# A change to a kernel

A Trainium2 kernel in Tile for eight cores. Each change is traced through the code before it is run; then its result is given, and at the end why.

## The inputs

From the reference program:

~~~python
kernel_name = 'mk_prb_d2_jaxref_r8_1374e3'
~~~

The reference program's inputs, by name, type and shape, before any split over the cores:

~~~text
L0_attn_x: bfloat16 [32, 256, 128]
L0_attn_W_qkv: bfloat16 [128, 384]
L0_attn_W_out: bfloat16 [128, 128]
L0_ffn_router_w: bfloat16 [64, 128]
L0_ffn_e_bias: bfloat16 [64]
L0_ffn_Wg: bfloat16 [64, 128, 64]
L0_ffn_Wu: bfloat16 [64, 128, 64]
L0_ffn_Wd: bfloat16 [64, 64, 128]
L0_ffn_SWg: bfloat16 [128, 128]
L0_ffn_SWu: bfloat16 [128, 128]
L0_ffn_SWd: bfloat16 [128, 128]
L1_attn_Wq: bfloat16 [128, 128]
L1_attn_bq: bfloat16 [128]
L1_attn_Wk: bfloat16 [128, 128]
L1_attn_bk: bfloat16 [128]
L1_attn_Wv: bfloat16 [128, 128]
L1_attn_bv: bfloat16 [128]
L1_attn_Wm1: bfloat16 [256, 128]
L1_attn_bm1: bfloat16 [128]
L1_attn_Wm2: bfloat16 [128, 128]
L1_attn_bm2: bfloat16 [128]
L1_attn_Wo: bfloat16 [256, 128]
L1_attn_bo: bfloat16 [128]
L1_ffn_gate_w: bfloat16 [8, 128]
L1_ffn_w1: bfloat16 [8, 256, 128]
L1_ffn_w2: bfloat16 [8, 128, 256]
L1_ffn_w3: bfloat16 [8, 256, 128]
~~~

## The kernel

This version passes the check below.

~~~python
import contextlib
import numpy as np
import ml_dtypes
import concourse.bass as bass
import concourse.tile as tile
from concourse import mybir
BF = mybir.dt.bfloat16
HF = mybir.dt.float16
I32 = mybir.dt.int32
U16 = mybir.dt.uint16
F32 = mybir.dt.float32
ACT = mybir.ActivationFunctionType
ALU = mybir.AluOpType
AX = mybir.AxisListType
def input_shard_spec():
    eight = (("core_a", "core_b", "hbm"), None, None)
    return {"L0_attn_x": eight, "L0_ffn_Wg": eight, "L0_ffn_Wu": eight, "L0_ffn_Wd": eight,
            "L1_ffn_w1": eight, "L1_ffn_w2": eight, "L1_ffn_w3": eight}
def _constants():
    P = np.arange(128)
    ident = np.eye(128, dtype=np.float32)
    blk = (P[:, None] // 8 == P[None, :] // 8).astype(np.float32)
    M2 = np.arange(256)
    caus = np.concatenate([np.where(M2[None, :] > 2 * P[:, None] + a, -1e30, 0.0) for a in range(2)], 1).astype(np.float32)
    inv = (1.0 / 500000.0 ** (np.arange(0, 8, 2, dtype=np.float32) / 8)).astype(np.float32)
    t = np.arange(256, dtype=np.float32)
    fr = t[:, None] * inv[None, :]
    emb = np.concatenate([fr, fr], -1)
    cos, sin = np.cos(emb), np.sin(emb)
    sc = 8.0 ** -0.5
    order = np.concatenate([2 * P, 2 * P + 1])
    cosq = np.tile(cos[order].T, (16, 1)) * sc
    sinq = np.tile(sin[order].T, (16, 1)) * sc
    ctk = cos.reshape(128, 16)
    stk = sin.reshape(128, 16)
    blkc = (P[:, None] // 8 == np.arange(16)[None, :]).astype(np.float32)
    cat = np.concatenate([ident, blk, blkc, cosq, sinq, ctk, stk], 1).astype(np.float16)
    E = np.arange(64)
    same = (E[:, None] % 2 == E[None, :] % 2).astype(np.float32)
    lower = same * (E[None, :] < E[:, None])
    rows = E[None, :].repeat(64, 0)
    cols = np.stack([32.0 * E, 64.0 * (E // 2), E % 2], 1)
    sort = np.concatenate([same, lower, cols, rows], 1).astype(np.float16)
    return np.concatenate([ident, caus], 1).astype(ml_dtypes.bfloat16), cat, sort
def kernel(tc, ins, outs):
    nc = tc.nc
    V, S, G, T, SY = nc.vector, nc.scalar, nc.gpsimd, nc.tensor, nc.sync
    out = outs[0]
    cb_np, ch_np, cs_np = _constants()
    constb = nc.inline_tensor(cb_np, name="kconstb")
    consth = nc.inline_tensor(ch_np, name="kconsth")
    consts_ = nc.inline_tensor(cs_np, name="kconsts")
    NCONST = ch_np.shape[1]
    coef_dr = nc.dram_tensor("coef_dr", [2, 64, 512], HF)
    gate_dr = nc.dram_tensor("gate_dr", [8, 1024], HF)
    ET = mybir.EngineType
    MAIN = 20
    CH = 4
    NQ = 6
    with (
        tc.tile_pool(name="w", bufs=1) as wp,
        tc.tile_pool(name="a", bufs=1) as ap_,
        tc.tile_pool(name="r", bufs=2) as rp,
        tc.tile_pool(name="r4", bufs=7) as r4,
        tc.tile_pool(name="cbp", bufs=7) as cbp,
        tc.tile_pool(name="sgp", bufs=4) as sgp,
        tc.tile_pool(name="bp", bufs=3) as bp,
        tc.tile_pool(name="ps", bufs=6, space=bass.MemoryType.PSUM) as pp,
        tc.tile_pool(name="pa", bufs=1, space=bass.MemoryType.PSUM) as pa,
    ):
        cnt = [0]
        def ps(shape=(128, 512), dt=F32):
            cnt[0] += 1
            return pp.tile(list(shape), dt, tag="ps", name=f"ps{cnt[0]}")
        def st(pool, shape, dt=HF, name=None, tag=None):
            cnt[0] += 1
            kw = {"tag": tag} if tag else {}
            return pool.tile(list(shape), dt, name=name or f"t{cnt[0]}", **kw)
        S.preload_act_table_set("natural_log_exp_and_others")
        x_sb = st(wp, [128, 8, 128], BF, name="x_sb")
        xr = ins["L0_attn_x"][:, :, :].rearrange("b (p h) d -> p b (h d)", p=128)
        cbf = st(wp, [128, 640], BF, name="cbf")
        rw_sb = st(wp, [64, 128], BF, name="rw_sb")
        eb_sb = st(wp, [128, 64], BF, name="eb_sb")
        ebc = st(wp, [64, 1], BF, name="ebc")
        csr = st(wp, [64, cs_np.shape[1]], name="csr")
        wqkv = st(wp, [128, 384], BF, name="wqkv")
        cst = st(wp, [128, NCONST], name="cst")
        SY.dma_start(out=x_sb[:, 0:4, :].rearrange("p (b h) d -> p b (h d)", b=2), in_=xr[:, 0:2, :])
        S.dma_start(out=ebc[:], in_=ins["L0_ffn_e_bias"][:].unsqueeze(1))
        SY.dma_start(out=rw_sb[:], in_=ins["L0_ffn_router_w"][:, :])
        S.dma_start(out=cbf[:, 0:128], in_=constb[:, 0:128])
        SY.dma_start(out=eb_sb[:], in_=ins["L0_ffn_e_bias"][:].unsqueeze(0).to_broadcast([128, 64]))
        S.dma_start(out=csr[:], in_=consts_[:, :])
        SY.dma_start(out=x_sb[:, 4:8, :].rearrange("p (b h) d -> p b (h d)", b=2), in_=xr[:, 2:4, :])
        swg, swu, swd = (st(wp, [128, 128], BF, name=n) for n in ("swg", "swu", "swd"))
        wout = st(wp, [128, 128], BF, name="wout")
        wg, wu = (st(bp, [128, 64, 64], BF, tag="big", name=n) for n in ("wg", "wu"))
        wd = st(bp, [128, 32, 128], BF, tag="big", name="wd")
        wsh = [st(wp, [128, 512], BF, name=f"wsh{k}", tag=f"wsh{k}") for k in range(3)]
        bcol = st(wp, [128, 4], BF, name="bcol")
        bo_sb = st(wp, [1, 128], BF, name="bo_sb")
        gw_sb = st(wp, [8, 128], BF, name="gw_sb")
        sq = {}
        for n in ("Wq", "Wk", "Wv", "Wm2"):
            sq[n] = st(wp, [128, 128], BF, name=n)
        for n in ("Wm1", "Wo"):
            sq[n] = st(wp, [128, 2, 128], BF, name=n)
        def mid_loads():
            SY.dma_start(out=swg[:], in_=ins["L0_ffn_SWg"][:, :])
            SY.dma_start(out=swu[:], in_=ins["L0_ffn_SWu"][:, :])
            SY.dma_start(out=swd[:], in_=ins["L0_ffn_SWd"][:, :])
            SY.dma_start(out=wout[:], in_=ins["L0_attn_W_out"][:, :])
        def late_loads():
            SY.dma_start(out=cbf[:, 128:640], in_=constb[:, 128:640])
            SY.dma_start(out=gw_sb[:], in_=ins["L1_ffn_gate_w"][:, :])
            for n in ("Wq", "Wk", "Wv", "Wm2"):
                SY.dma_start(out=sq[n][:], in_=ins["L1_attn_" + n][:, :])
            for n in ("Wm1", "Wo"):
                SY.dma_start(out=sq[n][:], in_=ins["L1_attn_" + n][:, :].rearrange("(a p) d -> p a d", p=128))
            for j, n in enumerate(("bq", "bv", "bm1", "bm2")):
                SY.dma_start(out=bcol[:, j:j + 1], in_=ins["L1_attn_" + n][:].unsqueeze(1))
            SY.dma_start(out=bo_sb[:], in_=ins["L1_attn_bo"][:].unsqueeze(0))
        l1rs = st(wp, [128, 1536], BF, name="l1rs", tag="l1rs")
        l1raw = l1rs[:, 0:768].rearrange("p (k f) -> p k f", k=3)
        l1sh = l1rs[:, 768:1536]
        l1w = st(wp, [128, 8, 768], BF, name="l1w")
        def l1_loads():
            for k, n in enumerate(("w1", "w3")):
                SY.dma_start(out=l1raw[:, k, :], in_=ins["L1_ffn_" + n][0, :, :].rearrange("(p a) d -> p (a d)", a=2))
            SY.dma_start(out=l1raw[:, 2, :], in_=ins["L1_ffn_w2"][0, :, :])
        def l1_transpose():
            p = ps((128, 6, 128), BF)
            for q in range(6):
                k, aa = q // 2, q % 2
                T.transpose(p[:, q, :], l1raw[:, k, 128 * aa:128 * aa + 128] if k < 2 else l1raw[:, 2, aa::2], ident)
            S.copy(l1sh, p[:].rearrange("p q f -> p (q f)"))
        def l1_gather():
            with tc.collective(replica_groups=[list(range(8))], shared_outs=[l1w[:]], sems=1) as cc:
                (recv,) = cc.sems
                cc.remote_dma_broadcast_einops(l1w[:], l1sh, remote_sem=recv, repeat="R p f -> S p R f")
                cc.wait_inc(recv, 16, acquire=[l1w[:]])
        def l1_w(e, k, aa):
            return l1w[:, e, 256 * k + 128 * aa:256 * k + 128 * aa + 128]
        ident = cbf[:, 0:128]
        caus = cbf[:, 128:640]
        idh = cst[:, 0:128]
        blkc = cst[:, 128:272]
        cosq = cst[:, 272:528]
        sinq = cst[:, 528:784]
        ctk = cst[:, 784:800].rearrange("p (a j) -> p a j", a=2)
        stk = cst[:, 800:816].rearrange("p (a j) -> p a j", a=2)
        same, lower = csr[:, 0:64], csr[:, 64:128]
        ecol, dcol, parc = csr[:, 128:129], csr[:, 129:130], csr[:, 130:131]
        iota64 = csr[:, 131:195]
        def load_shards():
            for k, n in enumerate(("Wg", "Wu")):
                SY.dma_start(out=wsh[k][:].rearrange("p (e i) -> p e i", e=8), in_=ins["L0_ffn_" + n][:, :, :].rearrange("e h i -> h e i"))
            SY.dma_start(out=wsh[2][:].rearrange("p (s h) -> p s h", s=4), in_=ins["L0_ffn_Wd"][:, :, :].rearrange("(s b) i h -> (b i) s h", b=2))
            SY.dma_start(out=cst[:], in_=consth[:, :])
            SY.dma_start(out=wqkv[:], in_=ins["L0_attn_W_qkv"][:, :])
        def gather_weights(k):
            full = (wg, wu, wd)[k][:].rearrange("p a b -> p (a b)").rearrange("p (r f) -> p r f", r=8)
            with tc.collective(replica_groups=[list(range(8))], shared_outs=[full], sems=1) as cc:
                (recv,) = cc.sems
                cc.remote_dma_broadcast_einops(full, wsh[k][:], remote_sem=recv, repeat="R p f -> S p R f")
                cc.wait_inc(recv, 16, acquire=[full])
        load_shards()
        for k in range(3):
            gather_weights(k)
        accs = [pa.tile([128, 4, 128], F32, name=f"acc{z}") for z in range(2)]
        zrow = st(wp, [1, 640], BF, name="zrow")
        G.memset(zrow[:], 0.0)
        ones1 = st(wp, [1, 128], name="ones1")
        G.memset(ones1[:], 1.0)
        onec = st(wp, [128, 1], name="onec")
        G.memset(onec[:], 1.0)
        epsc = st(wp, [128, 4], F32, name="epsc")
        G.memset(epsc[:, 2:3], -1e-6)
        G.memset(epsc[:, 3:4], 1e-6)
        G.memset(epsc[:, 0:1], 1e-5)
        G.memset(epsc[:, 1:2], -1.0)
        def accmm(i, lhsT, rhs):
            return T.matmul(accs[i // 4][:, i % 4, :], lhsT, rhs, start=False, stop=True, skip_group_check=True)
        for hb in range(2):
            T.matmul(accs[hb][:], zrow[:, 512:640], zrow[:, 0:512], start=True, stop=True, skip_group_check=True)
        rst = st(ap_, [64, 6], F32, name="rst")
        rmv = st(ap_, [64, 2], F32, name="rmv")
        V.bn_stats(rst[:], rw_sb[:])
        V.bn_aggr(rmv[:], rst[:])
        rwh, rwl = st(ap_, [64, 128], BF, name="rwh"), st(ap_, [64, 128], BF, name="rwl")
        V.tensor_scalar(rwh[:], rw_sb[:], rmv[:, 0:1], None, ALU.subtract)
        V.scalar_tensor_tensor(rwl[:], rw_sb[:], rmv[:, 0:1], rwh[:], ALU.subtract, ALU.subtract)
        p = ps((128, 2, 64), BF)
        T.transpose(p[:, 0, :], rwh[:], ident[0:64, 0:64])
        T.transpose(p[:, 1, :], rwl[:], ident[0:64, 0:64])
        rwT = st(ap_, [128, 2, 64], BF, name="rwT")
        S.copy(rwT[:], p[:])
        stt = st(ap_, [128, 8, 6], F32, name="bst")
        mv = st(ap_, [128, 8, 2], F32, name="mv")
        rstd = st(ap_, [128, 8], F32, name="rstd")
        lnv = st(ap_, [128, 8], F32, name="lnv")
        nmr = st(ap_, [128, 8], F32, name="nmr")
        nrs = st(ap_, [128, 8], F32, name="nrs")
        xn = st(ap_, [128, 8, 128], name="xn")
        xT = st(ap_, [128, 8, 128], BF, name="xT")
        xnT = st(ap_, [128, 1024], name="xnT")
        for hb in range(2):
            i4 = slice(4 * hb, 4 * hb + 4)
            p = ps((128, 4, 128), BF)
            for i in range(4 * hb, 4 * hb + 4):
                T.transpose(p[:, i - 4 * hb, :], x_sb[:, i, :], ident)
            S.copy(xT[:, i4, :], p[:])
        plog = ps((128, 8, 64))
        def ln0a(hb):
            i4 = slice(4 * hb, 4 * hb + 4)
            R4 = range(4 * hb, 4 * hb + 4)
            for i in R4:
                V.bn_stats(stt[:, i, :], x_sb[:, i, :])
            for i in R4:
                V.bn_aggr(mv[:, i, :], stt[:, i:i + 1, :])
            S.activation(lnv[:, i4], mv[:, i4, 1], ACT.Ln, bias=epsc[:, 0:1])
            S.activation(rstd[:, i4], lnv[:, i4], ACT.Exp, scale=-0.5)
            V.tensor_scalar(nrs[:, i4], rstd[:, i4], -1.0, None, ALU.mult)
            for i in R4:
                for j in range(2):
                    T.matmul(plog[:, i, :], xT[:, i, :], rwT[:, j, :], start=(j == 0), stop=(j == 1))
        def ln0b(hb, act):
            i4 = slice(4 * hb, 4 * hb + 4)
            R4 = range(4 * hb, 4 * hb + 4)
            V.tensor_tensor(nmr[:, i4], nrs[:, i4], mv[:, i4, 0], ALU.mult)
            for i in R4:
                if i % 4 < act:
                    S.activation(xn[:, i, :], x_sb[:, i, :], ACT.Identity, bias=nmr[:, i:i + 1], scale=rstd[:, i:i + 1])
                else:
                    V.tensor_scalar(xn[:, i, :], x_sb[:, i, :], mv[:, i, 0:1], rstd[:, i:i + 1], ALU.subtract, ALU.mult)
            p = ps((128, 4, 128), HF)
            for i in R4:
                T.transpose(p[:, i - 4 * hb, :], xn[:, i, :], idh)
            S.copy(xnT[:, 512 * hb:512 * hb + 512], p[:].rearrange("p a b -> p (a b)"))
        perm = idx = rrow = None
        def rank_experts():
            nonlocal perm, idx, rrow
            ebf = st(wp, [64, 1], F32, name="ebf")
            V.tensor_copy(ebf[:], ebc[:])
            parf = st(wp, [64, 1], F32, name="parf")
            V.tensor_copy(parf[:], parc)
            rk = st(wp, [64, 2], F32, name="rk")
            tmpr = st(wp, [64, 2, 64], name="tmpr")
            V.scalar_tensor_tensor(tmpr[:, 0, :], eb_sb[0:64, :], ebf[:], same, ALU.is_gt, ALU.mult, accum_out=rk[:, 0:1])
            V.scalar_tensor_tensor(tmpr[:, 1, :], eb_sb[0:64, :], ebf[:], lower, ALU.is_equal, ALU.mult, accum_out=rk[:, 1:2])
            rank = st(wp, [64, 1], F32, name="rank")
            V.tensor_tensor(rank[:], rk[:, 0:1], rk[:, 1:2], ALU.add)
            slotv = st(wp, [64, 1], F32, name="slotv")
            V.scalar_tensor_tensor(slotv[:], rank[:], 2.0, parf[:], ALU.mult, ALU.add)
            rank1 = st(wp, [64, 1], name="rank1")
            V.tensor_scalar(rank1[:], rank[:], 1.0, None, ALU.add)
            perm = st(wp, [64, 64], name="perm")
            V.tensor_scalar(perm[:], iota64, slotv[:], None, ALU.is_equal)
            yield
            pg_ = st(wp, [64, 4, 8, 16], name="pg_")
            V.tensor_copy(pg_[:], perm[:].rearrange("p (c j) -> p c j", c=4).unsqueeze(2).to_broadcast([64, 4, 8, 16]))
            pd_ = st(wp, [64, 2, 2, 4, 16], name="pd_")
            for b in range(2):
                V.tensor_copy(pd_[:, :, b, :, :], perm[:].rearrange("p (k s b) -> p k s b", k=2, b=2)[:, :, :, b].unsqueeze(2).to_broadcast([64, 2, 4, 16]))
            pidx = ps((128, 6))
            for c in range(4):
                T.matmul(pidx[:, c:c + 1], pg_[:, c, :, :].rearrange("p g j -> p (g j)"), ecol, start=True, stop=True)
            for c in range(2):
                T.matmul(pidx[:, 4 + c:5 + c], pd_[:, c, :, :, :].rearrange("p b g j -> p (b g j)"), dcol, start=True, stop=True)
            prow = ps((1, 64))
            T.matmul(prow[:], rank1[:], idh[0:64, 0:64], start=True, stop=True)
            yield
            idx = st(wp, [128, 4, 2], U16, name="idx")
            V.tensor_copy(idx[:, 0:2, :].rearrange("p a b -> p (a b)"), pidx[:, 0:4])
            V.tensor_copy(idx[:, 2:4, 0], pidx[:, 4:6])
            V.tensor_scalar(idx[:, 2:4, 1], pidx[:, 4:6], 32.0, None, ALU.add)
            rrow = st(wp, [1, 64], F32, name="rrow")
            V.tensor_copy(rrow[:], prow[:])
            yield
        ws = [[None] * 2 for _ in range(3)]
        def sort_weights(k, q):
            raw = (wg, wu, wd)[k]
            t = st(wp, [128, 32, 64], BF, name=f"ws{k}{q}")
            ws[k][q] = t
            r_ = raw[:].bitcast(F32)
            if k == 2:
                r_ = r_.rearrange("p s (q d) -> p (s q) d", q=2)
            G.indirect_copy(t[:].bitcast(F32), r_, idx[:, (2 if k == 2 else 0) + q, :], True)
        def pair_w(s):
            q, j = s // 16, s % 16
            return (ws[0][q][:, 2 * j:2 * j + 2, :].rearrange("p a b -> p (a b)"),
                    ws[1][q][:, 2 * j:2 * j + 2, :].rearrange("p a b -> p (a b)"),
                    ws[2][q][:].rearrange("p (q s) d -> p s q d", q=2)[:, j, :, :])
        coefs, coefTs, kreg = [], [None, None], [None, None]
        def router(hb):
            i4 = slice(4 * hb, 4 * hb + 4)
            sc = st(rp, [128, 4, 64], F32, tag="sc")
            for j in range(4):
                S.activation(sc[:, j, :], plog[:, 4 * hb + j, :], ACT.Exp, scale=nrs[:, 4 * hb + j:4 * hb + j + 1])
            S.activation(sc[:], sc[:], ACT.Ln, bias=1.0)
            S.activation(sc[:], sc[:], ACT.Exp, scale=-1.0)
            yield
            sfc = st(rp, [128, 4, 64], F32, tag="sfc")
            V.tensor_tensor(sfc[:], sc[:], eb_sb[:].unsqueeze(1).to_broadcast([128, 4, 64]), ALU.add)
            yield
            sv = sfc[:].rearrange("p t (g k) -> p (t g) k", k=8)
            h4, l4 = st(rp, [128, 32, 4], F32, tag="h4"), st(rp, [128, 32, 4], F32, tag="l4")
            V.tensor_tensor(h4[:], sv[:, :, 0:4], sv[:, :, 4:8], ALU.max)
            yield
            V.tensor_tensor(l4[:], sv[:, :, 0:4], sv[:, :, 4:8], ALU.min)
            yield
            h2, l2 = st(rp, [128, 32, 2], F32, tag="rh2"), st(rp, [128, 32, 2], F32, tag="rl2")
            V.tensor_tensor(h2[:], h4[:, :, 0:2], h4[:, :, 2:4], ALU.min)
            yield
            V.tensor_tensor(l2[:], l4[:, :, 0:2], l4[:, :, 2:4], ALU.max)
            yield
            V.tensor_tensor(l2[:], l2[:], h2[:], ALU.max)
            yield
            V.tensor_tensor(h2[:], h4[:, :, 0:2], h4[:, :, 2:4], ALU.max)
            yield
            g1, g2 = st(rp, [128, 32], F32, tag="g1"), st(rp, [128, 32], F32, tag="g2")
            V.tensor_tensor(g1[:], h2[:, :, 0], h2[:, :, 1], ALU.min)
            yield
            V.tensor_tensor(g2[:], l2[:, :, 0], l2[:, :, 1], ALU.max)
            yield
            V.tensor_tensor(g2[:], g2[:], g1[:], ALU.max)
            yield
            V.tensor_tensor(g1[:], h2[:, :, 0], h2[:, :, 1], ALU.max)
            yield
            gs = st(rp, [128, 4, 8], F32, tag="gs")
            V.tensor_tensor(gs[:].rearrange("p t g -> p (t g)"), g1[:], g2[:], ALU.add)
            yield
            gm8 = st(rp, [128, 4, 8], F32, tag="gm8")
            for j in range(4):
                V.max(gm8[:, j, :], gs[:, j, :])
            yield
            gmask = st(rp, [128, 32], F32, tag="gmask")
            V.tensor_tensor(gmask[:].rearrange("p (t g) -> p t g", g=8), gs[:], gm8[:, :, 3:4].to_broadcast([128, 4, 8]), ALU.is_ge)
            yield
            V.tensor_tensor(sv, sv, gmask[:].unsqueeze(2).to_broadcast([128, 32, 8]), ALU.mult)
            yield
            em8 = st(rp, [128, 4, 8], F32, tag="em8")
            rep = st(rp, [128, 4, 64], F32, tag="rep")
            ssum = st(rp, [128, 4], F32, tag="ssum")
            for j in range(4):
                V.max(em8[:, j, :], sfc[:, j, :])
            yield
            for j in range(4):
                V.match_replace(rep[:, j, :], em8[:, j, :], sfc[:, j, :], -1e30)
            yield
            for j in range(4):
                V.scalar_tensor_tensor(sc[:, j, :], rep[:, j, :], -1e29, sc[:, j, :], ALU.is_le, ALU.mult, accum_out=ssum[:, j:j + 1])
            yield
            V.tensor_scalar(ssum[:], ssum[:], 1e-20, 0.4, ALU.add, ALU.mult)
            yield
            V.reciprocal(ssum[:], ssum[:])
            yield
            coef = st(rp, [128, 4, 64], tag="coef")
            V.tensor_tensor(coef[:], sc[:], ssum[:].unsqueeze(2).to_broadcast([128, 4, 64]), ALU.mult)
            yield
            p = ps((64, 4, 128), HF)
            for j in range(4):
                T.transpose(p[:, j, :], coef[:, j, :], idh)
            pk = ps((1, 64))
            for j in range(4):
                T.matmul(pk[:], onec[:], coef[:, j, :], start=(j == 0), stop=(j == 3))
            ct = st(ap_, [64, 512], name=f"coefT{hb}")
            S.copy(ct[:], p[:].rearrange("p a b -> p (a b)"))
            coefTs[hb] = ct
            kv_ = st(rp, [1, 64], F32, tag="kv_")
            V.scalar_tensor_tensor(kv_[:], pk[:], 0.0, rrow[:], ALU.is_gt, ALU.mult)
            km = st(rp, [1, 1], F32, tag="km")
            V.tensor_reduce(km[:], kv_[:], AX.X, ALU.max)
            ki = st(ap_, [1, 1], I32, name=f"ki{hb}")
            V.tensor_copy(ki[:], km[:])
            kreg[hb] = ki
            yield
        cbt = {}
        def cb_view(hb, s):
            return cbt[(hb, s // CH)][:, s % CH, :]
        def cb_load(eng, hb, c0, n, dst):
            for b in range(2):
                src = coef_dr[hb, :, :].rearrange("(s b) t -> b s t", b=2)[b, c0:c0 + n, :].unsqueeze(0).to_broadcast([64, n, 512])
                eng.dma_start(out=dst[64 * b:64 * b + 64, 0:n, :], in_=src)
        def coef_dma(hb):
            p = ps((64, 512))
            T.matmul(p[:], perm[:], coefTs[hb][:], start=True, stop=True)
            cs_ = st(ap_, [64, 512], name=f"coefS{hb}")
            S.copy(cs_[:], p[:])
            SY.dma_start(out=coef_dr[hb, :, :], in_=cs_[:])
        def cb_main(hb, lo, hi):
            for c in range(lo, hi):
                t = cbt[(hb, c)] = st(cbp, [128, CH, 512], tag="cb", name=f"cb{hb}{c}")
                cb_load(SY, hb, CH * c, CH, t)
        wrot = st(ap_, [128, 256], BF, name="wrot")
        a = wrot[:].rearrange("p (h j) -> p h j", j=8)
        bsrc = wqkv[:, 0:256].rearrange("p (h j) -> p h j", j=8)
        G.tensor_scalar(a[:, :, 0:4], bsrc[:, :, 4:8], -1.0, None, ALU.mult)
        G.tensor_copy(a[:, :, 4:8], bsrc[:, :, 0:4])
        kf = st(ap_, [128, 2, 8, 128], name="kf")
        vo = st(ap_, [128, 8, 144], name="vo")
        G.memset(vo[:, :, 128:144], 1.0)
        qf = st(ap_, [128, 2, 1024], name="qf")
        lastexp = [None]
        def feat(fe, fr, u1, u2, tags):
            x0 = st(rp, [128, 512], tag=tags[0])
            V.tensor_tensor(x0[:], u1[:], u2[:], ALU.add)
            xm = st(rp, [128, 512], tag=tags[1])
            V.tensor_scalar(xm[:], x0[:], 0.0, None, ALU.min)
            lastexp[0] = S.activation(fe, xm[:], ACT.Exp)
            S.activation(fr, x0[:], ACT.Relu)
        def attn0(hb):
            i4 = slice(4 * hb, 4 * hb + 4)
            pk, pkr, pv = ps((128, 4, 128)), ps((128, 4, 128)), ps((128, 4, 128))
            for j in range(4):
                i = 4 * hb + j
                lt = xnT[:, 128 * i:128 * i + 128]
                T.matmul(pk[:, j, :], lt, wqkv[:, 128:256], start=True, stop=True)
                T.matmul(pkr[:, j, :], lt, wrot[:, 128:256], start=True, stop=True)
                T.matmul(pv[:, j, :], lt, wqkv[:, 256:384], start=True, stop=True)
            S.copy(vo[:, i4, 0:128], pv[:])
            pq, pqr = ps(), ps()
            T.matmul(pq[:], wqkv[:, 0:128], xnT[:, 512 * hb:512 * hb + 512], start=True, stop=True)
            T.matmul(pqr[:], wrot[:, 0:128], xnT[:, 512 * hb:512 * hb + 512], start=True, stop=True)
            q16 = [st(r4, [128, 512], tag="h") for _ in range(2)]
            S.copy(q16[0][:], pq[:])
            S.copy(q16[1][:], pqr[:])
            yield
            t1, t2 = st(rp, [128, 512], tag="rt1"), st(rp, [128, 512], tag="rt2")
            for tt, pz, tb in ((t1, pk, ctk), (t2, pkr, stk)):
                for b2 in range(2):
                    V.tensor_tensor(
                        tt[:, 256 * b2:256 * b2 + 256].rearrange("p (a h j) -> p a h j", a=2, j=8),
                        pz[:, 2 * b2:2 * b2 + 2, :].rearrange("p a (h j) -> p a h j", j=8),
                        tb.unsqueeze(2).to_broadcast([128, 2, 16, 8]), ALU.mult)
            yield
            feat(*(kf[:, z, i4, :].rearrange("p a b -> p (a b)") for z in range(2)), t1, t2, ("rx0", "rex"))
            t1, t2 = st(rp, [128, 512], tag="rt1"), st(rp, [128, 512], tag="rt2")
            for tt, pz, tb in ((t1, q16[0][:], cosq), (t2, q16[1][:], sinq)):
                V.tensor_tensor(tt[:].rearrange("p (b t) -> p b t", b=2), pz.rearrange("p (b t) -> p b t", b=2),
                                tb.unsqueeze(1).to_broadcast([128, 2, 256]), ALU.mult)
            yield
            feat(*(qf[:, z, 512 * hb:512 * hb + 512] for z in range(2)), t1, t2, ("u16", "onT"))
            yield
        def attn0_tail(hb):
            pkv = ps((128, 2, 144))
            for b2 in range(2):
                for j in range(4):
                    i = 4 * hb + 2 * b2 + j // 2
                    T.matmul(pkv[:, b2, :], kf[:, j % 2, i, :], vo[:, i, :], start=(j == 0), stop=(j == 3))
            kvm = st(rp, [128, 2, 144], tag="kvm")
            V.tensor_tensor(kvm[:], pkv[:], blkc.unsqueeze(1).to_broadcast([128, 2, 144]), ALU.mult)
            yield
            yield
            pn, pd = ps((128, 4, 128)), ps((128, 4, 16))
            for dst, cols in ((pd, slice(128, 144)), (pn, slice(0, 128))):
                for j in range(4):
                    for z in range(2):
                        qs = qf[:, z, 512 * hb + 128 * j:512 * hb + 128 * j + 128]
                        T.matmul(dst[:, j, :], qs, kvm[:, j // 2, cols], start=(z == 0), stop=(z == 1))
            dm = st(rp, [128, 4, 16], F32, tag="dm")
            V.tensor_scalar(dm[:], pd[:], 1e-6, None, ALU.max)
            V.reciprocal(dm[:], dm[:])
            yield
            on = st(rp, [128, 4, 128], tag="on")
            V.tensor_tensor(on[:].rearrange("p a (h j) -> p a h j", j=8), pn[:].rearrange("p a (h j) -> p a h j", j=8),
                            dm[:].unsqueeze(3).to_broadcast([128, 4, 16, 8]), ALU.mult)
            yield
            yield
            p = ps((128, 4, 128), HF)
            for j in range(4):
                T.transpose(p[:, j, :], on[:, j, :], idh)
            onT = st(rp, [128, 4, 128], tag="onT")
            S.copy(onT[:], p[:])
            yield
            yield
            for j in range(4):
                accmm(4 * hb + j, onT[:, j, :], wout[:])
            yield
        mulc = [0]
        lastmm, lastb, lastcm, lastsilu = [None], [None], [None], [None]
        def behind(last, f):
            if last[0] is None:
                f()
            else:
                with tc.issue_after(last[0]):
                    f()
        def mul_eng(frac):
            mulc[0] += frac
            if mulc[0] >= 1:
                mulc[0] -= 1
                return G
            return V
        class Unit:
            def __init__(self, w, rhs, base, cbv=None, frac=0.0, nat=False, pre=None, ev=False):
                self.w, self.rhs, self.base, self.cbv, self.frac, self.nat, self.pre, self.ev = w, rhs, base, cbv, frac, nat, pre, ev
            def a1(self):
                if self.pre:
                    self.pre()
                lg, lu, self.wd = self.w()
                rg, ru = self.rhs()
                pg, pu = ps(), ps()
                T.matmul(pg[:], lg, rg, start=True, stop=True)
                lastmm[0] = T.matmul(pu[:], lu, ru, start=True, stop=True).ins
                sg = st(sgp, [128, 512], tag="sg")
                lastsilu[0] = S.activation(sg[:], pg[:], ACT.Silu).ins
                if self.ev:
                    u16 = st(rp, [128, 512], tag="u16")
                    S.copy(u16[:], pu[:])
                    pu = u16
                self.pu, self.sg = pu, sg
            def a2(self):
                self.h = st(r4, [128, 512], tag="h")
                V.tensor_tensor(self.h[:], self.pu[:], self.sg[:], ALU.mult)
            def a3(self):
                if self.cbv is not None:
                    h2_ = st(r4, [128, 512], tag="h2")
                    eng = mul_eng(self.frac)
                    m = eng.tensor_tensor(h2_[:], self.h[:], self.cbv(), ALU.mult)
                    if eng is V:
                        lastcm[0] = m.ins
                    self.h = h2_
            def b(self):
                lastb[0] = unit_b(self.h, self.wd, self.base, self.nat)
        def unit_b(h, wdn, base, nat=False):
            for j in range(4):
                c0 = 256 * (j // 2) + j % 2
                m = accmm(base + j, h[:, c0:256 * (j // 2) + 256:2] if nat else h[:, 128 * j:128 * j + 128], wdn)
            return m.ins
        def xh(hb):
            return xnT[:, 512 * hb:512 * hb + 512]
        def shared0(hb):
            return Unit(lambda: (swg[:], swu[:], swd[:]), lambda: (xh(hb), xh(hb)), 4 * hb)
        def routed0(hb, s, cbv, frac, ev=False):
            return Unit(lambda: pair_w(s), lambda: (xh(hb), xh(hb)), 4 * hb, cbv, frac, ev=ev)
        def step(fillers):
            while fillers:
                try:
                    hp = fillers[0].__name__ in ("ln1", "gate")
                    with tc.high_priority() if hp else contextlib.nullcontext():
                        with contextlib.ExitStack() as order:
                            for last in (lastmm, lastsilu):
                                if last[0] is not None:
                                    order.enter_context(tc.issue_after(last[0]))
                            next(fillers[0])
                    return
                except StopIteration:
                    fillers.pop(0)
        def drain(fillers):
            while fillers:
                step(fillers)
        carry, npipe = [], [0]
        def pipe(unit, pend, lag=5):
            pend.append(unit)
            if pend[-1]:
                behind(lastb, pend[-1].a1)
            if len(pend) > 1 and pend[-2]:
                behind(lastcm, pend[-2].a2)
            if len(pend) > 2 and pend[-3]:
                pend[-3].a3()
            while len(pend) > lag:
                u = pend.pop(0)
                if u:
                    u.b()
        def run_units(units, fillers=(), rest=True, flush=True, pend=None, first=False):
            pend = carry if pend is None else pend
            lists = [f if isinstance(f, list) else [f] for f in fillers]
            lastmm[0] = lastb[0] = lastcm[0] = lastsilu[0] = None
            for u in units:
                if first:
                    for f in lists:
                        step(f)
                npipe[0] += first
                pipe(u, pend, 4 if npipe[0] > 20 else 5)
                if not first:
                    for f in lists:
                        step(f)
            if flush:
                while any(pend):
                    pipe(None, pend)
                    for f in lists:
                        step(f)
                pend.clear()
            if rest:
                for f in lists:
                    drain(f)
        cxx = st(wp, [128, CH, 512], name="cxx")
        sgx, hx = (st(wp, [128, 512], name=n, tag=t) for n, t in (("sgx", "wsh0"), ("hx", "wsh1")))
        def chunks(hb):
            n = kreg[hb]
            K = nc.values_load(n[0:1, 0:1], min_val=0, max_val=32, engines=[ET.PE, ET.Activation, ET.DVE, ET.Pool])
            pgx, pux = ps(), ps()
            def extra(c0):
                if c0 >= 32:
                    return
                with tc.If(K > c0):
                    cb_load(G, hb, c0, CH, cxx)
                    for s in range(c0, c0 + CH):
                        lg, lu, ld = pair_w(s)
                        T.matmul(pgx[:], lg, xh(hb), start=True, stop=True)
                        T.matmul(pux[:], lu, xh(hb), start=True, stop=True)
                        S.activation(sgx[:], pgx[:], ACT.Silu)
                        V.tensor_tensor(hx[:], pux[:], sgx[:], ALU.mult)
                        V.tensor_tensor(hx[:], hx[:], cxx[:, s - c0, :], ALU.mult)
                        unit_b(hx, ld, 4 * hb)
                    extra(c0 + CH)
            extra(MAIN)
        sqT = fold = bqk = bm1f = bh = bl = gwT = None
        def prep_small():
            nonlocal sqT, fold, bqk, bm1f, bh, bl, gwT
            p = ps((128, 4, 128), BF)
            for j, n in enumerate(("Wq", "Wk", "Wv", "Wm2")):
                T.transpose(p[:, j, :], sq[n][:], ident)
            yield
            sqT = st(wp, [128, 4, 128], BF, name="sqT")
            S.copy(sqT[:], p[:])
            p = ps((128, 4, 128))
            T.matmul(p[:, 0, :], sqT[:, 0, :], sqT[:, 1, :], start=True, stop=True)
            T.matmul(p[:, 1, :], sqT[:, 2, :], sq["Wo"][:, 1, :], start=True, stop=True)
            T.matmul(p[:, 2, :], sqT[:, 3, :], sq["Wo"][:, 0, :], start=True, stop=True)
            T.matmul(p[:, 3, 0:1], sqT[:, 1, :], bcol[:, 0:1], start=True, stop=True)
            yield
            fold = st(wp, [128, 3, 128], name="fold")
            S.copy(fold[:, 0:2, :], p[:, 0:2, :])
            S.mul(fold[:, 2, :], p[:, 2, :], 0.25)
            bqk = st(wp, [128, 1], F32, name="bqk")
            V.tensor_copy(bqk[:], p[:, 3, 0:1])
            bm1f = st(wp, [128, 1], F32, name="bm1f")
            V.tensor_copy(bm1f[:], bcol[:, 2:3])
            p = ps((1, 128))
            T.matmul(p[:], bcol[:, 3:4], sq["Wo"][:, 0, :], start=True, stop=False)
            T.matmul(p[:], bcol[:, 1:2], sq["Wo"][:, 1, :], start=False, stop=False)
            T.matmul(p[:], ones1[:, 0:1], bo_sb[:], start=False, stop=True)
            bh, bl = st(wp, [1, 128], name="bh"), st(wp, [1, 128], name="bl")
            V.tensor_copy(bh[:], p[:])
            V.tensor_tensor(bl[:], p[:], bh[:], ALU.subtract)
            p = ps((128, 8), BF)
            T.transpose(p[:], gw_sb[:], ident[0:8, 0:8])
            gwT = st(wp, [128, 8], BF, name="gwT")
            V.tensor_copy(gwT[:], p[:])
            yield
        x1T = st(ap_, [128, 4, 260], name="x1T")
        G.memset(x1T[:, :, 0:4], 0.0)
        xn1 = st(ap_, [128, 8, 128], name="xn1")
        mhalf = st(wp, [128, 4], F32, name="mhalf")
        G.memset(mhalf[:], -0.5)
        def x1tile(i):
            return x1T[:, i // 2, 4 + i % 2:260:2]
        def x1half(hb, w=0):
            return x1T[:, 2 * hb:2 * hb + 2, 4 - w:260 - w]
        def ln1(hb):
            acc = accs[hb]
            st1 = st(rp, [128, 4, 6], F32, tag="st1")
            mv1 = st(rp, [128, 4, 2], F32, tag="mv1")
            for i in range(4):
                V.bn_stats(st1[:, i, :], acc[:, i, :])
            for i in range(4):
                V.bn_aggr(mv1[:, i, :], st1[:, i:i + 1, :])
            ve = st(rp, [128, 4], F32, tag="ve")
            V.tensor_scalar(ve[:], mv1[:, :, 1], 1e-5, None, ALU.add)
            ngm = st(rp, [128, 4], F32, tag="ngm")
            V.tensor_scalar(ngm[:], mv1[:, :, 0], -1.0, None, ALU.mult)
            rs1 = st(rp, [128, 4], F32, tag="rs1")
            G.tensor_tensor(rs1[:], ve[:], mhalf[:], ALU.pow)
            nb1 = st(rp, [128, 4], F32, tag="nb1")
            G.tensor_tensor(nb1[:], ngm[:], rs1[:], ALU.mult)
            yield
            yield
            yield
            for i in range(4):
                o = xn1[:, 4 * hb + i, :]
                if i < 2:
                    S.activation(o, acc[:, i, :], ACT.Identity, bias=nb1[:, i:i + 1], scale=rs1[:, i:i + 1])
                else:
                    V.tensor_scalar(o, acc[:, i, :], mv1[:, i, 0:1], rs1[:, i:i + 1], ALU.subtract, ALU.mult)
            yield
            yield
            p = ps((128, 4, 128), HF)
            for j in range(4):
                T.transpose(p[:, j, :], xn1[:, 4 * hb + j, :], idh)
            S.copy(x1T[:, 2 * hb:2 * hb + 2, 4:260].rearrange("p b (c t) -> p b t c", t=2), p[:].rearrange("p (b t) c -> p b t c", b=2))
            yield
        gbs, gTs = [None, None], [None, None]
        def gate(hb):
            pgt = ps((128, 4, 8))
            for i in range(4):
                T.matmul(pgt[:, i, :], x1tile(4 * hb + i), gwT[:], start=True, stop=True)
            yield
            lg = st(rp, [128, 4, 8], F32, tag="lg")
            V.tensor_copy(lg[:], pgt[:])
            gm = st(rp, [128, 4, 8], F32, tag="gm")
            for i in range(4):
                V.max(gm[:, i, :], lg[:, i, :])
            th = st(rp, [128, 4], F32, tag="th")
            V.tensor_tensor(th[:], gm[:, :, 1], gm[:, :, 0], ALU.subtract)
            yield
            S.activation(th[:], th[:], ACT.Tanh, scale=0.5)
            yield
            w2_ = st(rp, [128, 4], F32, tag="w2_")
            V.tensor_scalar(w2_[:], th[:], 0.5, 0.5, ALU.mult, ALU.add)
            c1 = st(rp, [128, 4, 8], F32, tag="c1")
            c2 = st(rp, [128, 4, 8], F32, tag="c2")
            V.tensor_tensor(c1[:], lg[:], gm[:, :, 0:1].to_broadcast([128, 4, 8]), ALU.is_ge)
            V.tensor_tensor(c1[:], c1[:], th[:].unsqueeze(2).to_broadcast([128, 4, 8]), ALU.mult)
            V.tensor_tensor(c2[:], lg[:], gm[:, :, 1:2].to_broadcast([128, 4, 8]), ALU.is_ge)
            V.tensor_tensor(c2[:], c2[:], w2_[:].unsqueeze(2).to_broadcast([128, 4, 8]), ALU.mult)
            gwt = st(rp, [128, 4, 8], tag="gwt")
            V.tensor_tensor(gwt[:], c2[:], c1[:], ALU.subtract)
            yield
            if hb == 0:
                yield
            p = ps((8, 4, 128), HF)
            for i in range(4):
                T.transpose(p[:, i, :], gwt[:, i, :], idh)
            gT = st(rp, [8, 512], tag="gT")
            S.copy(gT[:].rearrange("p (b c t) -> p b t c", b=2, t=2), p[:].rearrange("p (b t) c -> p b t c", b=2))
            gTs[hb] = gT
            if hb == 0:
                yield
            gbs[hb] = st(bp, [128, 8, 512], tag="big", name=f"gb{hb}")
            SY.dma_start(out=gate_dr[:, 512 * hb:512 * hb + 512], in_=gT[:])
            for c in range(2):
                SY.dma_start(out=gbs[hb][:, 4 * c:4 * c + 4, :],
                             in_=gate_dr[4 * c:4 * c + 4, 512 * hb:512 * hb + 512].unsqueeze(0).to_broadcast([128, 4, 512]))
            yield
        isd = float(1.0 / np.sqrt(128.0))
        qp = st(ap_, [128, 1024], name="qp")
        vp = st(ap_, [128, 8, 128], name="vp")
        def attn1(hb):
            p = ps()
            T.matmul(p[:], fold[:, 0, :], x1half(hb), start=True, stop=True)
            S.activation(qp[:, 512 * hb:512 * hb + 512], p[:], ACT.Identity, bias=bqk[:])
            p = ps((128, 4, 128))
            for j in range(4):
                b, c = 2 * hb + j // 2, j % 2
                T.matmul(p[:, j, :], x1T[:, b, 4 + 128 * c:132 + 128 * c], fold[:, 1, :], start=True, stop=True)
            S.copy(vp[:, 4 * hb:4 * hb + 4, :], p[:])
            yield
            yield
            m8 = st(rp, [128, 4, 8], F32, tag="m8")
            regs = []
            for b in (2 * hb, 2 * hb + 1):
                if not regs:
                    scs = st(cbp, [128, 4, 256], F32, tag="cb", name=f"scs{hb}")
                psc = ps((128, 2, 256))
                for a in range(2):
                    rg = psc[:, a, :]
                    T.matmul(rg, qp[:, 256 * b + a:256 * b + 256:2], x1T[:, b, 4:260], start=True, stop=False, skip_group_check=True)
                    T.matmul(rg, ident, caus[:, 256 * a:256 * a + 256], start=False, stop=True, skip_group_check=True)
                    regs.append(scs[:, len(regs), :])
                S.copy(scs[:, len(regs) - 2:len(regs), :], psc[:])
            for k_, rg in enumerate(regs):
                V.max(m8[:, k_, :], rg)
            yield
            nm = st(rp, [128, 4], F32, tag="nm")
            V.tensor_scalar(nm[:], m8[:, :, 0], -isd, None, ALU.mult)
            yield
            exs, rsum = [], st(rp, [128, 4], F32, tag="rsum")
            for k_, rg in enumerate(regs):
                ex = st(rp, [128, 256], F32, tag=("rt1", "rt2", "rx0", "rx1")[k_])
                S.activation(ex[:], rg, ACT.Exp, bias=nm[:, k_:k_ + 1], scale=isd)
                exs.append(ex)
            pbs = []
            yield
            for k_, rg in enumerate(regs):
                V.scalar_tensor_tensor(exs[k_][:], rg, m8[:, k_, 7:8], exs[k_][:], ALU.is_ge, ALU.mult, accum_out=rsum[:, k_:k_ + 1])
            V.reciprocal(rsum[:], rsum[:])
            yield
            for bb in range(2):
                pb = st(rp, [128, 2, 256], tag="rex")
                for a in range(2):
                    k_ = 2 * bb + a
                    V.tensor_scalar(pb[:, a, :], exs[k_][:], rsum[:, k_:k_ + 1], None, ALU.mult)
                pbs.append(pb)
            yield
            yield
            for bb in range(2):
                b = 2 * hb + bb
                p = ps((128, 2, 2, 128), HF)
                for a in range(2):
                    for c in range(2):
                        T.transpose(p[:, a, c, :], pbs[bb][:, a, 128 * c:128 * c + 128], idh)
                pT = st(rp, [128, 2, 2, 128], tag="kvm")
                S.copy(pT[:], p[:])
                pbs[bb] = pT
            yield
            yield
            for bb in range(2):
                b = 2 * hb + bb
                for a in range(2):
                    for c in range(2):
                        accmm(2 * b + a, pbs[bb][:, a, c, :], vp[:, 2 * b + c, :])
            yield
            for z in (bh, bl):
                T.matmul(accs[hb][:], ones1[:], z[:].unsqueeze(1).to_broadcast([1, 4, 128]), start=False, stop=True, skip_group_check=True)
            yield
        lBs = []
        def local1(hb):
            if not lBs:
                lBs.append(st(wp, [128, 4, 260], name="lB", tag="l1rs"))
                G.memset(lBs[0][:, :, 0:4], 0.0)
            lB = lBs[0]
            pA, pB = ps(), ps()
            T.matmul(pA[:], sq["Wm1"][:, 0, :], x1half(hb), start=True, stop=True)
            T.matmul(pB[:], sq["Wm1"][:, 1, :], x1half(hb), start=True, stop=True)
            lA = st(rp, [128, 2, 256], tag="u16")
            S.activation(lA[:], pA[:].rearrange("p (b t) -> p b t", b=2), ACT.Identity, bias=bm1f[:])
            S.copy(lB[:, 2 * hb:2 * hb + 2, 4:260], pB[:].rearrange("p (b t) -> p b t", b=2))
            yield
            yield
            zs, sws = {}, {}
            for n in range(1, 12):
                if n <= 4:
                    zs[n] = st(r4, [128, 2, 256], tag="h2")
                    G.tensor_tensor(zs[n][:], lA[:], lB[:, 2 * hb:2 * hb + 2, 4 - n:260 - n], ALU.add)
                if n - 4 in zs:
                    sws[n - 4] = st(r4, [128, 512], tag="h2")
                    S.activation(sws[n - 4][:], zs[n - 4][:].rearrange("p b t -> p (b t)"), ACT.Silu)
                if n - 7 in sws:
                    unit_b(sws[n - 7], fold[:, 2, :], 4 * hb, True)
                yield
        def gather(hb):
            y = st(ap_, [128, 4, 128], BF, name=f"y{hb}")
            V.tensor_copy(y[:], accs[hb][:])
            every = st(bp, [128, 8, 512], BF, tag="big", name=f"every{hb}")
            with tc.collective(replica_groups=[list(range(8))], shared_outs=[every[:]], sems=1) as cc:
                (recv,) = cc.sems
                cc.remote_dma_broadcast_einops(every[:], y[:].rearrange("p a b -> p (a b)"), remote_sem=recv, repeat="R p f -> S p R f")
                cc.wait_inc(recv, 16, acquire=[every[:]])
            ov = out[:, :, :].rearrange("(r z b) (p h) d -> z p r b (h d)", z=2, b=2, p=128)
            for r in range(8):
                SY.dma_start(out=ov[hb][:, r, :, :], in_=every[:, r, :].rearrange("p (b d) -> p b d", b=2))
        def gather_quarter(b):
            y = st(ap_, [128, 2, 128], BF, name=f"y{b}")
            V.tensor_copy(y[:], accs[b // 2][:, 2 * (b % 2):2 * (b % 2) + 2, :])
            every = st(bp, [128, 8, 256], BF, tag="big", name=f"every{b}")
            with tc.collective(replica_groups=[list(range(8))], shared_outs=[every[:]], sems=1) as cc:
                (recv,) = cc.sems
                cc.remote_dma_broadcast_einops(every[:], y[:].rearrange("p a b -> p (a b)"), remote_sem=recv, repeat="R p f -> S p R f")
                cc.wait_inc(recv, 16, acquire=[every[:]])
            ov = out[:, :, :].rearrange("(r q) (p h) d -> q p r (h d)", q=4, p=128)
            for c in range(2):
                (S if c == 1 and b == 3 else SY).dma_start(out=ov[b][:, 4 * c:4 * c + 4, :], in_=every[:, 4 * c:4 * c + 4, :])
        class Half(Unit):
            def __init__(self, e, aa, b):
                self.e, self.aa, self.bt = e, aa, b
            def a1(self):
                e, aa, b = self.e, self.aa, self.bt
                if aa == 0:
                    for z in range(3):
                        mkxc(b // 2, e + z, V)
                p = ps((128, 2, 256))
                T.matmul(p[:, 0, :], l1_w(e, 0, aa), x1T[:, b, 4:260], start=True, stop=True)
                lastmm[0] = T.matmul(p[:, 1, :], l1_w(e, 1, aa), allxc[b // 2][e][:, b % 2, :], start=True, stop=True).ins
                sg = st(sgp, [128, 256], tag="sg")
                lastsilu[0] = S.activation(sg[:], p[:, 0, :], ACT.Silu).ins
                self.p, self.sg = p, sg
            def a2(self):
                self.h = st(r4, [128, 256], tag="h")
                V.tensor_tensor(self.h[:], self.p[:, 1, :], self.sg[:], ALU.mult)
            def a3(self):
                pass
            def b(self):
                for a in range(2):
                    m = accmm(2 * self.bt + a, self.h[:, a::2], l1_w(self.e, 2, self.aa))
                lastb[0] = m.ins
        def alternate(*gs):
            gs = list(gs)
            while gs:
                for g in list(gs):
                    try:
                        next(g)
                    except StopIteration:
                        gs.remove(g)
        PAD = {ET.Pool}
        ALLM = {ET.Pool, ET.PE, ET.Activation, ET.DVE}
        W = (5, 13, 33, 24, 36, 41)
        def wait(n):
            for _ in range(n):
                yield
        allxc = [{}, {}]
        def mkxc(hb, e, eng):
                xcs = allxc[hb]
                if e < 8 and e not in xcs:
                    xc = st(r4, [128, 2, 256], tag="xc")
                    eng.tensor_tensor(xc[:], x1half(hb), gbs[hb][:, e, :].rearrange("p (b t) -> p b t", b=2), ALU.mult)
                    xcs[e] = xc
        def moe1(hb, pool_from):
            xcs = allxc[hb]
            def mk(e, aa):
                def pre():
                    if hb == 1:
                        mkxc(hb, e + aa, V)
                    elif aa == 0:
                        for z in range(3):
                            mkxc(hb, e + z, V if (e + z) % 2 == pool_from else G)
                return Unit(lambda: (l1_w(e, 0, aa), l1_w(e, 1, aa), l1_w(e, 2, aa)), lambda: (x1half(hb), xcs[e][:]),
                            4 * hb, nat=True, pre=pre)
            return [mk(e, aa) for e in range(8) for aa in range(2)]
        with tc.manual_schedule(engines=PAD):
            ln0a(0)
            rk_ = rank_experts()
            next(rk_)
            r0, r1 = router(0), router(1)
            next(r0)
            ln0a(1)
            next(rk_)
            next(r1)
            ln0b(0, 1)
            next(rk_)
            a0, a1 = attn0(0), attn0(1)
            l1_loads()
            for _ in range(6):
                next(r0)
            ln0b(1, 1)
            next(a0)
            for q in range(2):
                for k in range(3):
                    sort_weights(k, q)
            l1_transpose()
            l1_gather()
            alternate(r0, a0, a1)
            coef_dma(0)
            mid_loads()
            cb_main(0, 0, 5)
            for i in range(8):
                accmm(i, xT[:, i, :], ident)
            late_loads()
            def route1():
                yield from r1
                coef_dma(1)
                cb_main(1, 0, 2)
                yield
            rt = [route1()]
            with tc.issue_after(lastexp[0].ins):
                run_units([shared0(0), shared0(1)] + [routed0(0, s, (lambda s=s: cb_view(0, s)), 0.6 if s > 4 else 0.0, s % 3 == 0) for s in range(MAIN)],
                          [[attn0_tail(0), attn0_tail(1), prep_small()], rt, rt], flush=False)
        cb_main(1, 2, 5)
        chunks(0)
        chunks(1)
        def pre_xc(hb, n):
            prev = None
            for e in range(n + 1):
                if prev is not None:
                    xc = allxc[hb][e - 1] = st(r4, [128, 2, 256], tag="xc")
                    V.tensor_tensor(xc[:], x1half(hb), prev[:], ALU.mult)
                if e < n:
                    prev = ps((128, 2, 256))
                    T.matmul(prev[:], idh[0:8, e:e + 1].to_broadcast([8, 128]), gTs[hb][:], start=True, stop=True)
                yield
        f0 = [wait(W[0]), ln1(0), gate(0)]
        g0 = [wait(W[1]), attn1(0)]
        h0 = [wait(W[2]), local1(0)]
        f1 = [wait(W[3]), ln1(1), gate(1), pre_xc(1, 3)]
        g1 = [wait(W[4]), attn1(1)]
        h1 = [wait(W[5]), local1(1)]
        m0, m1 = moe1(0, 1), moe1(1, 1)
        ha, hc = ([Half(n // 2, n % 2, b) for n in range(16 - NQ, 16)] for b in (2, 3))
        with tc.manual_schedule(engines=ALLM):
            run_units([routed0(1, s, (lambda s=s: cb_view(1, s)), (0.4 if s < 8 else 0.6) if s < 16 else 0.0) for s in range(MAIN)] + m0 + m1[:10],
                      [f0, g0, h0, f1, g1, h1], rest=False, first=True, flush=False)
            drain(f0)
            drain(g0)
            drain(h0)
        gather(0)
        with tc.manual_schedule(engines=ALLM):
            run_units(m1[10:16 - NQ] + ha + hc[:5], [f1, g1, h1], flush=False, first=True)
        gather_quarter(2)
        with tc.manual_schedule(engines=ALLM):
            run_units(hc[5:])
        gather_quarter(3)
~~~

## The check

Each version is built for the chip and then run in the instruction-level simulator with its race detector on. The run must end, and the outputs must be finite and agree with the reference within bounds. A version can fail by a data race, a semaphore race, a deadlock, NaN or inf, wrong values, a read of memory that it has not written, or a refusal by the build. The simulator fills memory that was never written with NaN and refuses most reads of bytes that still belong to an earlier tile. Tile gives a tile its slot at its first write; tiles of one tag take their slots in the order in which the code first writes them, while other ready work may be reordered; a deadlock over slots is found when the kernel is built.

## Change 1, to the kernel above

~~~diff
--- before.py
+++ after.py
@@ -875,7 +875,7 @@
                         gs.remove(g)
         PAD = {ET.Pool}
         ALLM = {ET.Pool, ET.PE, ET.Activation, ET.DVE}
-        W = (5, 13, 33, 24, 36, 41)
+        W = (5, 13, 33, 24, 37, 31)
         def wait(n):
             for _ in range(n):
                 yield
~~~

### Trace

1. One hunk: `W = (5, 13, 33, 24, 36, 41)` becomes `(5, 13, 33, 24, 37, 31)`. `W[4]` delays `attn1(1)` in `g1` by one call. `W[5]` brings `local1(1)` in `h1` ten calls forward. Touched by the move: `x1T`, `lB` (tag `l1rs`), `lA` (tag `u16`), `accs[1]`, the `ps` tag, and tag `h2` in pool `r4` (`bufs=7`).

2. Call numbers. With `first=True`, `run_units` steps each of `[f0, g0, h0, f1, g1, h1]` once, in that order, per unit. `step` pops an exhausted `wait` and continues into the next generator in the same call. So `wait(n)` uses calls 1..n and the follower starts at call n+1. The first run has 20 + 16 + 10 = 46 calls.

3. Does `local1(1)` read `x1half(1)` before it is written? `ln1(1)` starts at call 25. It has three yields after `nb1`, then the `xn1` writes at call 28, an empty segment at 29, and the transposes with `S.copy(x1T[...])` at call 30. `local1(1)` starts at call 32, after that copy in code order, so the dependency is tracked from writer to reader. No read of unwritten bytes here.

4. Does the order of the two `local1` generators matter for `lB`? `local1(0)` starts at call 34, now after `local1(1)` at 32. `if not lBs:` makes the tile and clears columns 0:4 for all four batches, whichever comes first. Each half then writes its own `2 * hb:2 * hb + 2`. The earlier tenant of `l1rs` had its last reads in `l1_transpose` and `l1_gather`, long before. This closes.

5. `attn1(1)` starts at call 38 rather than 37, after `x1T` at call 30. Its inputs `fold` and `bqk` come from `prep_small`, in an earlier run. One call later takes away no producer.

6. Tag `h2`. In `local1`, segment 1 writes `lA` and `lB`, segment 2 is empty, and segment 3 is n=1. So `h0` runs n = call − 35 and `h1` runs n = call − 33. The loop makes `zs[n]` for n ≤ 4 and `sws[n - 4]` from n = 5, both with `tag="h2"`.
Earlier `h2` users are the routed units' `a3`. Unit 20 reaches `a3` at call 22 and `b` by call 24, so those tiles have all their readers issued earlier. The `m0` and `m1` units have `cbv` None and make no `h2` tile.

7. First writes of `h2`, in code order:
call 34: h1 z1 (1).
call 35: h1 z2 (2).
call 36: h0 z1 (3), h1 z3 (4).
call 37: h0 z2 (5), h1 z4 (6).
call 38: h0 z3 (7), then h1 n=5, `sws[1]` (8).

8. Is any of the seven free when the eighth needs its slot? The only reader of h1 z1 is `S.activation(sws[n - 4][:], zs[n - 4][:]...)`, which is the very instruction that writes tile 8. Its input must stay alive until it executes, and it cannot execute until it has an output slot. The readers of h1 z2, z3, z4 are the activations at calls 39, 40, 41, each writing a later `h2` tile. The readers of h0 z1, z2, z3 are at calls 40, 41, 42, likewise writing later `h2` tiles. All seven slots are held by tiles whose releases lie at or behind tile 8.

9. Can reordering rescue it? First writes of one tag keep code order, so h1 `sws[1]` cannot go ahead of h0 z3, and no later `sws` can go ahead of it. Other ready work makes no `h2` slot free. The cycle does not depend on timing.

10. Cross-check against the old values. There `local1(1)` started at call 42 with z1 at 44. `local1(0)` made z1..z4 at calls 36..39 and s1..s4 at 40..43. At 40, four z's plus s1 make 5; at 43 its z's have all had their readers issued, so seven slots always leave a next release ahead. The overlap of two z sets is new with 31.

11. Other tags: `lA` uses `u16` with two slots, one per half, and each is read by Pool additions that come before the stuck point or behind it. `ps` takes two more banks at call 32 and two at 34, read by copies at once. Neither is met before the `h2` cycle.

12. Weighing: the `h2` cycle is certain on every schedule, and slot deadlocks are found while the kernel is built, before any simulated access. The forecast is a deadlock at build, at h1's first `sws` write in call 38.

Verdict before the run: it deadlocks (chance of passing: 3 in 100).

### Result

The version deadlocked.

~~~text
concourse.bass_interp.DeadlockException: Deadlock detected!
Tile t569_2107 (needed by I-2108, InstActivation from kernel.py::819) is waiting for a slot of tag 'h2' of pool 'r4' (bufs=7); all of that tag's slots are held by t536_2015, t544_2040, t549_2054, t551_2058, t556_2072, t559_2078, t564_2092.
Tile ps587_2161 (needed by I-2163, InstMatmult from kernel.py::504) is waiting for a slot of tag 'ps' of pool 'ps' (bufs=6); all of that tag's slots are held by ps570_2109, ps571_2110, ps577_2127, ps578_2128, ps584_2143, ps585_2149.
If the tiles on a line above must be live at the same time, raise bufs= for their tag or give some of them another tag.
Core 0, ins I-2114, InstActivation from kernel.py::507 deadlocked waiting for instruction I-2108, InstActivation from kernel.py::819 to start in instruction I-2114
Core 0, ins I-2122, InstTensorTensor from kernel.py::816 deadlocked waiting for instruction I-2108, InstActivation from kernel.py::819 to start in instruction I-2122
Core 0, ins I-2126, InstActivation from kernel.py::819 deadlocked waiting for instruction I-2114, InstActivation from kernel.py::507 to start in instruction I-2126
Core 0, ins I-2126, InstActivation from kernel.py::819 deadlocked waiting for instruction I-2122, InstTensorTensor from kernel.py::816 to start in instruction I-2126
Core 0, ins I-2132, InstActivation from kernel.py::507 deadlocked waiting for instruction I-2126, InstActivation from kernel.py::819 to start in instruction I-2132
Core 0, ins I-2132, InstActivation from kernel.py::507 deadlocked waiting for instruction I-2114, InstActivation from kernel.py::507 to start in instruction I-2132
Core 0, ins I-2134, InstTensorTensor from kernel.py::515 deadlocked waiting for instruction I-2114, InstActivation from kernel.py::507 to complete in instruction I-2134
Core 0, ins I-2140, InstActivation from kernel.py::819 deadlocked waiting for instruction I-2126, InstActivation from kernel.py::819 to start in instruction I-2140
[cut]
~~~

## Trying a fix

Steps 7 and 8 found it: `t569_2107` is the eighth `h2` tile, `I-2108` at line 819 the first `sws` activation of `local1(1)`, and the seven holders are its and `local1(0)`'s `zs`. The `zs` need slots outside `h2`; four idle `rp` tags supply them.

~~~diff
--- before.py
+++ after.py
@@ -813,5 +813,5 @@
             for n in range(1, 12):
                 if n <= 4:
-                    zs[n] = st(r4, [128, 2, 256], tag="h2")
+                    zs[n] = st(rp, [128, 2, 256], tag=("sc", "sfc", "rep", "on")[n - 1])
                     G.tensor_tensor(zs[n][:], lA[:], lB[:, 2 * hb:2 * hb + 2, 4 - n:260 - n], ALU.add)
                 if n - 4 in zs:
~~~

Each of the four tags has two slots, one per half, and its router or `attn0_tail` tiles were last read in the first run. All are 1024 bytes per partition, so no space is added. In `h2` at most six `sws` tiles live together, at calls 41 to 43, against seven slots. The `ps` line should go too. The remaining risk is a second hidden wait after call 38. Chance of passing: 91 in 100.

The patched version passed the check.

The run confirms that moving the `zs` tiles out of `h2` removes the slot wait and leaves no other fault that the check finds; the patched version was not run on a chip. Both delays stay, so it cures without giving up the overlap. The forecast's "last read in the first run" means the earlier `run_units` call, not the trace's 46-call "first run"; `router(0)` had finished before it. A separate tag for `sws` is another place; it was not tried.

## Why change 1 failed

The rule comes with the check: a tile takes its slot at its first write, and first writes of one tag keep code order. A write that is itself the reader the oldest tile waits for cannot be the one that frees the slot it itself needs.

Before the change, `local1(1)` wrote its first `zs` at call 44, after `local1(0)` had issued every `zs` reader by call 43. The two sets of `zs` never overlapped, so seven slots were enough. The `ps` line likely followed from the stalled Activation; it was gone once `h2` was mended.

On a chip. The build stops while the instructions are being ordered, so no program exists and nothing reaches a chip.

The trace in hindsight. Steps 7 and 8 decided it, and both hold: the first-write order counts seven `zs` tiles before the `sws` activation that alone would free the first.

Step 11 left `ps` as not met before the `h2` cycle. The message lists a `ps` wait beside it, but the patched version touches only the `zs` tags and passes, so that wait was no independent fault. No step rested on left-out lines.

To carry over. When a change of delays makes two copies of a generator overlap, list the first writes of each shared tag in code order and check that at each write past `bufs` enough earlier tiles have all their readers able to run without that write. A reader that itself waits for the slot, or for a tile of the tag first written behind it, cannot free one.
